# A change to a kernel

A Trainium2 kernel in Tile for eight cores. Each change is traced through the code before it is run; then its result is given, and at the end why.

## The inputs

From the reference program:

~~~python
kernel_name = 'mk_adj_preln_d2_adj_512_a450c2'
def setup_float32(seed: int = 0):
    np.random.seed(seed)
    _w = jnp.asarray
    def _rec_inputs():
        import jax
        import jax.numpy as jnp
        _gk = jax.random.key(0)
        x = -0.0002928 + 1 * jax.random.normal(jax.random.fold_in(_gk, 1), (128, 128, 512), jnp.float32)
        _a = jax.random.bernoulli(jax.random.fold_in(_gk, 2), 0.03125, (128, 128, 128))
        _a = jnp.logical_or(_a, jnp.swapaxes(_a, -1, -2))
        _a = jnp.logical_or(_a, jnp.eye(128, dtype=bool))
        _af = _a.astype(jnp.float32)
        _af = _af * jax.random.uniform(jax.random.fold_in(_gk, 3), (128, 128, 128), jnp.float32, 0.05, 1)
        adj = _af
        _nm = jnp.ones((128, 128), dtype=bool)
        nodemask = jnp.where(_nm, 1.0, 0.0).astype(jnp.float32)
        return x, adj, nodemask
    x, adj, nodemask = _rec_inputs()
    def _L0_gnn_setup():
        import jax, jax.numpy as jnp
        import numpy as np
        B, N, DIN, DOUT, K = (4, 2048, 512, 512, 3)
        key = jax.random.key(0)
        ks = jax.random.split(key, 8)
        X = jax.random.normal(ks[0], (B, N, DIN), dtype=jnp.float32)
        A = jax.random.uniform(ks[1], (B, N, N), dtype=jnp.float32)
        Wv = jax.random.normal(ks[2], (DIN, DOUT), dtype=jnp.float32) * 0.02
        bv = jax.random.normal(ks[3], (DOUT,), dtype=jnp.float32) * 0.02
        aw = jax.random.normal(ks[4], (2 * DOUT, 1), dtype=jnp.float32) * 0.05
        ab = jax.random.normal(ks[5], (1,), dtype=jnp.float32) * 0.05
        Wk = jax.random.normal(ks[6], (K, DIN, DOUT), dtype=jnp.float32) * 0.02
        bk = jax.random.normal(ks[7], (K, DOUT), dtype=jnp.float32) * 0.02
        return {'X': X, 'A': A, 'Wv': Wv, 'bv': bv, 'aw': aw, 'ab': ab, 'Wk': Wk, 'bk': bk}
    _L0_gnn_all = _L0_gnn_setup()
    _L0_gnn_in = {k: v for k, v in _L0_gnn_all.items() if k in ('Wv', 'bv', 'aw', 'ab', 'Wk', 'bk', )}
    del _L0_gnn_all
    def _L1_gnn_setup():
        import jax, jax.numpy as jnp
        import numpy as np
        B, N, IN_DIM, ATT_DIM = (2, 8192, 512, 512)
        key = jax.random.key(0)
        k1, k2, k3, k4 = jax.random.split(key, 4)
        X = jax.random.normal(k1, (B, N, IN_DIM), dtype=jnp.float32)
        adj = jax.random.uniform(k2, (B, N, N), dtype=jnp.float32)
        mask = jnp.ones((B, N), dtype=jnp.float32)
        Wqk = jax.random.normal(k3, (IN_DIM, 2 * ATT_DIM), dtype=jnp.float32) / np.sqrt(IN_DIM)
        Wv = jax.random.normal(k4, (IN_DIM, IN_DIM), dtype=jnp.float32) / np.sqrt(IN_DIM)
        return {'X': X, 'adj': adj, 'mask': mask, 'Wqk': Wqk, 'Wv': Wv}
    _L1_gnn_all = _L1_gnn_setup()
    _L1_gnn_in = {k: v for k, v in _L1_gnn_all.items() if k in ('Wqk', 'Wv', )}
    del _L1_gnn_all
    return {
        "x": x,
        "adj": adj,
        "nodemask": nodemask,
        "L0_gnn_Wv": _L0_gnn_in["Wv"],
        "L0_gnn_bv": _L0_gnn_in["bv"],
        "L0_gnn_aw": _L0_gnn_in["aw"],
        "L0_gnn_ab": _L0_gnn_in["ab"],
        "L0_gnn_Wk": _L0_gnn_in["Wk"],
        "L0_gnn_bk": _L0_gnn_in["bk"],
        "L1_gnn_Wqk": _L1_gnn_in["Wqk"],
        "L1_gnn_Wv": _L1_gnn_in["Wv"],
    }
def setup_inputs():
    return {k: jnp.asarray(v).astype(jnp.bfloat16) for k, v in setup_float32(0).items()}
~~~

## The kernel

This version passes the check below. Lines that stand in the diff are not repeated here, as marked.

~~~python
from contextlib import ExitStack
from concourse import bass, mybir
from concourse.libnrt import ArmIdentity, PhysicalAddress, get_dma_mask_from_physical
from concourse.masks import make_identity
BF = mybir.dt.bfloat16
F32 = mybir.dt.float32
ALU = mybir.AluOpType
ACT = mybir.ActivationFunctionType
AX = mybir.AxisListType
ET = mybir.EngineType
NB = 16
D = 512
# ... lines 13 to 22 stand in the diff
        "x": (c, None, None),
        "adj": (c, None, None),
        "nodemask": (c, None),
    }
def _phys_by_logical():
    phys = {}
    for k in range(512):
        a = ArmIdentity(k, n=512)
        phys[(a.node_id_4, a.logical)] = a.pa.phys
    return phys
class St:
    pass
def kernel(tc, ins, outs):
    nc = tc.nc
    x_d, adj_d, mask_d = ins["x"], ins["adj"], ins["nodemask"]
    out_d = outs[0]
    NG = len(GROUPS)
    with ExitStack() as es:
        def pool(name, bufs, **kw):
            return es.enter_context(tc.tile_pool(name=name, bufs=bufs, **kw))
        const = pool("const", 1)
        work = pool("work", 2)
        accp = pool("acc", 4, space=bass.MemoryType.PSUM)
        trp = pool("trp", 2, space=bass.MemoryType.PSUM)
        smp = pool("smp", 2, space=bass.MemoryType.PSUM)
# ... lines 48 to 117 stand in the diff
                for c in range(KC):
                    nc.tensor.matmul(pu[:, 2 * k:2 * k + 2], lhsT=wvT[:, c, k * 128:(k + 1) * 128], rhs=awr[:, c, :],
                                     start=(c == 0), stop=(c == KC - 1))
            nc.vector.tensor_copy(u[:].rearrange("p k t -> p (k t)"), pu[:, 0:8])
            pc = smp.tile([128, D], F32, name="sm")
            for t in range(2):
                for c in range(KC):
                    nc.tensor.matmul(pc[:, 0:1], lhsT=bvb[:, c, :], rhs=awbv[:, t * 4 + c:t * 4 + c + 1],
                                     start=(t == 0 and c == 0), stop=(t == 1 and c == KC - 1))
# ... lines 127 to 145 stand in the diff
            st = work.tile([128, 6], F32, name=name + "st", bufs=4)
            nc.vector.bn_stats(st[:], xin)
            nc.vector.bn_aggr(q.mv[:, b, :], st[:])
        def ln_rstd(q, name):
            n = q.n
            q.rstd = work.tile([128, GN], F32, name=name + "rs")
            nc.vector.tensor_scalar(q.rstd[:, 0:n], q.mv[:, 0:n, 1], LN_EPS, None, ALU.add)
            nc.gpsimd.tensor_tensor(q.rstd[:, 0:n], q.rstd[:, 0:n], mhalf[:, 0:n], ALU.pow)
        def ln_norm(q, xin, name):
            hs = []
            for b in range(q.n):
                h = work.tile([128, D], BF, name=name + "h", bufs=4)
                nc.vector.tensor_scalar(h[:], xin[b], q.mv[:, b, 0:1], q.rstd[:, b:b + 1], ALU.subtract, ALU.mult)
# ... lines 159 to 183 stand in the diff
            q = G[g]
            for b in range(q.n):
                xb = work.tile([128, D], F32, name="xb", bufs=4)
                nc.gpsimd.tensor_tensor(xb[:], q.x[b], bsum[:], ALU.add)
                q.xb.append(xb)
        def l0_s(g):
            q = G[g]
            n = q.n
            ps = smp.tile([128, D], F32, name="sm")
            for b in range(n):
# ... lines 194 to 227 stand in the diff
            nc.scalar.copy(q.TT[:, 0:q.n, :], ptt[:, 0:q.n, :])
        def l0_Y(g, b):
            q = G[g]
            p = accp.tile([128, D], F32, name="acc")
            for k in range(KC):
                nc.tensor.matmul(p[:], lhsT=q.hT[:, k, bs(b)], rhs=wk[2][:, k, :], start=(k == 0), stop=(k == KC - 1))
            y = work.tile([128, D], BF, name="y", bufs=4)
            nc.scalar.copy(y[:], p[:])
            q.y.append(y)
        def l0_Z(g, b):
            q = G[g]
            p = accp.tile([128, D], F32, name="acc")
            for k in range(KC):
                nc.tensor.matmul(p[:], lhsT=q.hT[:, k, bs(b)], rhs=wk[1][:, k, :], start=(k == 0), stop=False)
            nc.tensor.matmul(p[:], lhsT=q.TT[:, b, :], rhs=q.y[b][:], start=False, stop=True)
            z = work.tile([128, D], BF, name="z", bufs=4)
            nc.scalar.copy(z[:], p[:])
            q.z.append(z)
        def l0_H(g, b):
            q = G[g]
            p = accp.tile([128, D], F32, name="acc")
            for k in range(KC):
                nc.tensor.matmul(p[:], lhsT=q.hT[:, k, bs(b)], rhs=wk[0][:, k, :], start=(k == 0), stop=False)
# ... lines 251 to 258 stand in the diff
                ln_rstd(q, "b")
        def l1_norm(g):
# ... lines 261 to 290 stand in the diff
            pw = smp.tile([128, D], F32, name="sm")
            nc.tensor.transpose(pw[0:n, 0:128], q.w[:, 0:n], identf[:])
            wr = work.tile([GN, 128], F32, name="wr")
            nc.vector.scalar_tensor_tensor(wr[0:n, :], pw[0:n, 0:128], INV_SCALE, maskr[0:n, g, :], ALU.mult, ALU.mult)
            mx = work.tile([GN, 4], F32, name="mx")
# ... lines 296 to 304 stand in the diff
            pp = smp.tile([128, D], F32, name="sm")
# ... lines 306 to 318 stand in the diff
            lo, hi = G[g].s, G[g].s + G[g].n
            for wv, (s0, n) in enumerate(WAVES):
                if lo < s0 + n <= hi:
                    send(wv)
        phys_of = _phys_by_logical()
        out_v = out_d[:, :, :].rearrange("(r b) i d -> i r b d", r=8)
        out_f = out_d[:, :, :].rearrange("(r b) i d -> r (b i d)", r=8)
        def send(wv):
            s0, n = WAVES[wv]
            sem = cc.sems[wv]
            sv = xt[:, s0:s0 + n, :]
# ... lines 330 to 337 stand in the diff
                    nc.sync.dma_start(out=out_v[:, 0, s0:s0 + n, :], in_=sv)
                    cc.wait_inc(sem, inc, acquire=[recv[wv][:]])
                    if wv < DRAM_WAVES:
                        nc.sync.dma_start(out=out_f[1:8, s0 * 128 * D:(s0 + n) * 128 * D],
                                          in_=recv[wv][:].rearrange("r b i d -> r (b i d)"))
                    else:
                        for b in range(n):
                            nc.sync.dma_start(out=out_v[:, 1:8, s0 + b, :], in_=recv[wv][:, :, b, :])
                else:
                    tgt = phys_of[(arm.node_id_4, arm.logical - rank)]
                    pa = PhysicalAddress.from_phys(tgt, node_id=arm.node_id_4)
                    dst = (recv[wv][rank - 1, :, :, :].rearrange("b i d -> i b d") if wv < DRAM_WAVES
                           else recv[wv][:, rank - 1, :, :])
                    cc.remote_dma(dst, sv, remote_sem=sem, pid=pa.pnc, routing_id=pa.rid,
                                  dma_engine_mask=get_dma_mask_from_physical(arm.pa.phys, tgt))
        def prep_pool():
            nc.gpsimd.tensor_tensor(bsum[:], bk[:, 0, :], bk[:, 1, :], ALU.add)
            nc.gpsimd.tensor_tensor(bsum[:], bsum[:], bk[:, 2, :], ALU.add)
        def prep_adjm(g):
# ... lines 357 to 438 stand in the diff
~~~

## The check

Each version is built for the chip and then run in the instruction-level simulator with its race detector on. The run must end, and the outputs must be finite and agree with the reference within bounds. A version can fail by a data race, a semaphore race, a deadlock, NaN or inf, wrong values, a read of memory that it has not written, or a refusal by the build. The simulator fills memory that was never written with NaN and refuses most reads of bytes that still belong to an earlier tile. Tile gives a tile its slot at its first write; tiles of one tag take their slots in the order in which the code first writes them, while other ready work may be reordered; a deadlock over slots is found when the kernel is built.

## Change 1, to the kernel above

~~~diff
--- before.py
+++ after.py
@@ -13,10 +13,10 @@
 KC = D // 128
 LN_EPS = 1e-5
 INV_SCALE = 1.0 / (512.0 ** 0.5)
-GROUPS = [(2 * i, 2) for i in range(8)]
-WAVES = [(0, 2), (2, 2), (4, 2), (6, 2), (8, 2), (10, 2), (12, 1), (13, 1), (14, 1), (15, 1)]
-DRAM_WAVES = 3
 GN = 2
+GROUPS = [(2 * i, 2) for i in range(7)] + [(14, 1), (15, 1)]
+WAVES = [(2 * i, 2) for i in range(6)] + [(b, 1) for b in range(12, 16)]
+DRAM_WAVES = 2
 def input_shard_spec():
     c = ("core_a", "core_b", "hbm")
     return {
@@ -48,70 +48,76 @@
         dpool = pool("dland", 1, space=bass.MemoryType.DRAM)
         recv = [const.tile([128, 7, n, D], BF, name=f"recv{i}") if i >= DRAM_WAVES else
                 dpool.tile([7, n, 128, D], BF, name=f"recv{i}") for i, (s, n) in enumerate(WAVES)]
+        Mt = const.tile([128, KC, 8, 64], BF, name="Mt")
         cc = es.enter_context(tc.collective(
-            replica_groups=[list(range(8))], shared_outs=[r[:] for r in recv], sems=len(WAVES)))
+            replica_groups=[list(range(8))], shared_outs=[r[:] for r in recv] + [Mt[:]], sems=len(WAVES) + 1))
         xt = const.tile([128, NB, D], BF, name="xt")
         adj = const.tile([128, NB, 128], BF, name="adj")
         adjm = const.tile([128, NB, 128], BF, name="adjm")
         maskr = const.tile([GN, NG, 128], BF, name="maskr")
         wk = [const.tile([128, KC, D], BF, name=f"wk{i}") for i in range(3)]
         wv0 = const.tile([128, KC, D], BF, name="wv0")
-        wqk = const.tile([128, KC, 2 * D], BF, name="wqk")
+        wq = const.tile([128, KC, D], BF, name="wq")
+        wks = const.tile([64, D], BF, name="wks")
         wv1 = const.tile([128, KC, D], BF, name="wv1")
         rows = const.tile([12, 128], BF, name="rows")
         bk = const.tile([128, 3, D], BF, name="bk")
         abt = const.tile([128, 1], BF, name="abt")
         wview = lambda w: w.rearrange("(k p) c -> p k c", p=128)
         bview = lambda t, a, b: t[a:b, :, :].rearrange("b i d -> i b d")
+        sp, aq = nc.sync, nc.scalar
+        sp.dma_start(out=xt[:, 0, :], in_=x_d[0, :, :])
+        sp.dma_start(out=xt[:, 1, :], in_=x_d[1, :, :])
+        aq.dma_start(out=rows[0:8, :], in_=ins["L0_gnn_aw"][:, :].rearrange("(r c) o -> r (c o)", c=128))
+        sp.dma_start(out=wv0[:], in_=wview(ins["L0_gnn_Wv"][:, :]))
+        aq.dma_start(out=rows[8:12, :], in_=ins["L0_gnn_bv"][:].rearrange("(r c) -> r c", c=128))
+        sp.dma_start(out=wk[2][:], in_=wview(ins["L0_gnn_Wk"][2, :, :]))
+        aq.dma_start(out=abt[:], in_=ins["L0_gnn_ab"][:].partition_broadcast(128))
+        sp.dma_start(out=adj[:, 0:4, :], in_=bview(adj_d, 0, 4))
+        sp.dma_start(out=wq[:], in_=wview(ins["L1_gnn_Wqk"][:, 0:D]))
+        spid = nc.sync.partition_id()
+        sp.dma_start(out=wks[:], in_=ins["L1_gnn_Wqk"][bass.ds(spid * 64, 64), D:2 * D])
+        sp.dma_start(out=xt[:, 2:4, :], in_=bview(x_d, 2, 4))
+        sp.dma_start(out=wk[1][:], in_=wview(ins["L0_gnn_Wk"][1, :, :]))
+        sp.dma_start(out=wk[0][:], in_=wview(ins["L0_gnn_Wk"][0, :, :]))
+        sp.dma_start(out=bk[:], in_=ins["L0_gnn_bk"][:, :].partition_broadcast(128))
+        sp.dma_start(out=xt[:, 4:6, :], in_=bview(x_d, 4, 6))
+        sp.dma_start(out=adjm[:], in_=mask_d[:, :].partition_broadcast(128))
+        sp.dma_start(out=wv1[:], in_=wview(ins["L1_gnn_Wv"][:, :]))
+        sp.dma_start(out=xt[:, 6:10, :], in_=bview(x_d, 6, 10))
+        sp.dma_start(out=adj[:, 4:, :], in_=bview(adj_d, 4, NB))
+        sp.dma_start(out=xt[:, 10:NB, :], in_=bview(x_d, 10, NB))
+        for g, (s, n) in enumerate(GROUPS):
+            sp.dma_start(out=maskr[0:n, g, :], in_=mask_d[s:s + n, :])
         ident = const.tile([128, 128], BF, name="ident")
         make_identity(nc, ident[:])
         mhalf = const.tile([128, 4], F32, name="mhalf")
         nc.gpsimd.memset(mhalf[:], -0.5)
         identf = const.tile([128, 128], F32, name="identf")
-        nc.gpsimd.tensor_copy(identf[:], ident[:])
-        nc.sync.dma_start(out=xt[:, 0, :], in_=x_d[0, :, :])
-        nc.scalar.dma_start(out=wv0[:], in_=wview(ins["L0_gnn_Wv"][:, :]))
-        nc.sync.dma_start(out=xt[:, 1, :], in_=x_d[1, :, :])
-        nc.scalar.dma_start(out=rows[0:8, :], in_=ins["L0_gnn_aw"][:, :].rearrange("(r c) o -> r (c o)", c=128))
-        nc.sync.dma_start(out=rows[8:12, :], in_=ins["L0_gnn_bv"][:].rearrange("(r c) -> r c", c=128))
-        nc.sync.dma_start(out=wk[2][:], in_=wview(ins["L0_gnn_Wk"][2, :, :]))
-        nc.sync.dma_start(out=abt[:], in_=ins["L0_gnn_ab"][:].partition_broadcast(128))
-        nc.sync.dma_start(out=adj[:, 0:6, :], in_=bview(adj_d, 0, 6))
-        nc.sync.dma_start(out=wk[1][:], in_=wview(ins["L0_gnn_Wk"][1, :, :]))
-        nc.sync.dma_start(out=wqk[:], in_=wview(ins["L1_gnn_Wqk"][:, :]))
-        nc.sync.dma_start(out=wk[0][:], in_=wview(ins["L0_gnn_Wk"][0, :, :]))
-        nc.sync.dma_start(out=xt[:, 2:6, :], in_=bview(x_d, 2, 6))
-        nc.sync.dma_start(out=bk[:], in_=ins["L0_gnn_bk"][:, :].partition_broadcast(128))
-        nc.sync.dma_start(out=adjm[:], in_=mask_d[:, :].partition_broadcast(128))
-        for g, (s, n) in enumerate(GROUPS):
-            nc.sync.dma_start(out=maskr[0:n, g, :], in_=mask_d[s:s + n, :])
-        nc.sync.dma_start(out=wv1[:], in_=wview(ins["L1_gnn_Wv"][:, :]))
-        nc.sync.dma_start(out=xt[:, 6:10, :], in_=bview(x_d, 6, 10))
-        nc.sync.dma_start(out=adj[:, 6:, :], in_=bview(adj_d, 6, NB))
-        nc.sync.dma_start(out=xt[:, 10:NB, :], in_=bview(x_d, 10, NB))
         awbv = const.tile([128, 12], BF, name="awbv")
         u = const.tile([128, KC, 2], BF, name="u")
         c0 = const.tile([128, 2], F32, name="c0")
         bsum = const.tile([128, D], F32, name="bsum")
-        M = const.tile([128, KC, D], BF, name="M")
-        def transpose_w(wt, cofs, dst):
+        bs = lambda b: slice(b * 128, (b + 1) * 128)
+        def transpose_w(wt, dst):
             for half in range(2):
                 p = trp.tile([128, 2, KC, 128], BF, name="tr")
                 for ci in range(2):
                     cch = half * 2 + ci
                     for k in range(KC):
-                        nc.tensor.transpose(p[:, ci, k, :], wt[:, k, cofs + cch * 128:cofs + (cch + 1) * 128], ident[:])
-                nc.scalar.copy(dst[:, half * 2:half * 2 + 2, :], p[:].rearrange("p a k c -> p a (k c)"))
+                        nc.tensor.transpose(p[:, ci, k, :], wt[:, k, cch * 128:(cch + 1) * 128], ident[:])
+                (nc.scalar.copy if half == 0 else nc.vector.tensor_copy)(
+                    dst[:, half * 2:half * 2 + 2, :], p[:].rearrange("p a k c -> p a (k c)"))
         def prep_u1():
             pt = trp.tile([128, 1024], BF, name="tr")
             nc.tensor.transpose(pt[:, 0:12], rows[:, :], ident[0:12, 0:12])
             nc.vector.tensor_copy(awbv[:], pt[:, 0:12])
-            wvT = work.tile([128, KC, D], BF, name="ahT")
-            transpose_w(wv0, 0, wvT)
-            bvb = work.tile([128, KC, 128], BF, name="ez")
+            wvT = work.tile([128, KC, D], BF, name="wT", bufs=1)
+            transpose_w(wv0, wvT)
+            return wvT
+        def prep_u2(wvT):
+            bvb = work.tile([128, KC, 128], BF, name="bvb", bufs=1)
             nc.vector.tensor_copy(bvb[:], awbv[:, 8:12].unsqueeze(2).to_broadcast([128, KC, 128]))
-            return wvT, bvb
-        def prep_u2(wvT, bvb):
             awr = awbv[:, 0:8].rearrange("p (t k) -> p k t", t=2)
             pu = smp.tile([128, D], F32, name="sm")
             for k in range(KC):
@@ -127,19 +133,30 @@
             nc.vector.tensor_tensor(c0[:, 0:1], pc[:, 0:1], abt[:], ALU.add)
             nc.vector.tensor_scalar(c0[:, 1:2], c0[:, 0:1], 0.2, None, ALU.mult)
         def prep_M1():
-            wqT = work.tile([128, KC, D], BF, name="bhT")
-            wkT = work.tile([128, KC, D], BF, name="bhT")
-            transpose_w(wqk, 0, wqT)
-            transpose_w(wqk, D, wkT)
+            wqT = work.tile([128, KC, D], BF, name="wT", bufs=1)
+            transpose_w(wq, wqT)
+            p = trp.tile([128, KC, 64], BF, name="tr")
+            for k in range(KC):
+                nc.tensor.transpose(p[:, k, :], wks[:, k * 128:(k + 1) * 128], ident[0:64, 0:64])
+            wkT = work.tile([128, KC, 64], BF, name="wksT", bufs=1)
+            nc.scalar.copy(wkT[:], p[:])
             return wqT, wkT
         def prep_M2(wqT, wkT):
-            for k in range(KC):
-                p = accp.tile([128, D], F32, name="acc")
+            p = accp.tile([128, KC, 64], F32, name="acc")
+            for k in range(KC):
                 for a in range(KC):
-                    nc.tensor.matmul(p[:], lhsT=wqT[:, a, k * 128:(k + 1) * 128], rhs=wkT[:, a, :],
+                    nc.tensor.matmul(p[:, k, :], lhsT=wqT[:, a, k * 128:(k + 1) * 128], rhs=wkT[:, a, :],
                                      start=(a == 0), stop=(a == KC - 1))
-                nc.scalar.copy(M[:, k, :], p[:])
-        bs = lambda b: slice(b * 128, (b + 1) * 128)
+            mine = work.tile([128, KC, 64], BF, name="mine", bufs=1)
+            nc.scalar.copy(mine[:], p[:])
+            sem = cc.sems[len(WAVES)]
+            inc = cc.remote_dma_broadcast_einops(Mt[:], mine[:], remote_sem=sem, repeat="R p k c -> S p k R c")
+            cc.wait_inc(sem, inc, acquire=[Mt[:]])
+        G = [St() for _ in range(NG)]
+        for g, (s, n) in enumerate(GROUPS):
+            G[g].s, G[g].n = s, n
+            G[g].x = [xt[:, s + b, :] for b in range(n)]
+            G[g].x1, G[g].t, G[g].xb, G[g].y, G[g].z = [], [], [], [], []
         def ln_stats(q, b, xin, name):
             if b == 0:
                 q.mv = work.tile([128, GN, 2], F32, name=name + "mv")
@@ -159,25 +176,20 @@
                 hs.append(h)
             return hs
         def tr(hs, name):
-            n = len(hs)
             hT = work.tile([128, KC, GN * 128], BF, name=name + "hT")
-            p = trp.tile([128, 2, KC, 128], BF, name="tr")
-            for b in range(n):
+            for b in range(len(hs)):
+                p = trp.tile([128, KC, 128], BF, name="tr")
                 for k in range(KC):
-                    nc.tensor.transpose(p[:, b, k, :], hs[b][:, k * 128:(k + 1) * 128], ident[:])
-                nc.scalar.activation(hT[:, :, b * 128:(b + 1) * 128], p[:, b, :, :], ACT.Relu)
+                    nc.tensor.transpose(p[:, k, :], hs[b][:, k * 128:(k + 1) * 128], ident[:])
+                nc.scalar.activation(hT[:, :, bs(b)], p[:], ACT.Relu)
             return hT
-        G = [St() for _ in range(NG)]
-        for g, (s, n) in enumerate(GROUPS):
-            G[g].s, G[g].n = s, n
-            G[g].x = [xt[:, s + b, :] for b in range(n)]
-            G[g].x1, G[g].xb, G[g].y, G[g].z = [], [], [], []
-        def l0_ln(g):
+        def l0_ln1(g):
             q = G[g]
             for b in range(q.n):
                 ln_stats(q, b, q.x[b], "a")
             ln_rstd(q, "a")
-            q.h = ln_norm(q, q.x, "a")
+        def l0_ln2(g):
+            G[g].h = ln_norm(G[g], G[g].x, "a")
         def l0_tr(g):
             G[g].hT = tr(G[g].h, "a")
         def l0_xb(g):
@@ -194,34 +206,45 @@
                 for k in range(KC):
                     nc.tensor.matmul(ps[:, 2 * b:2 * b + 2], lhsT=q.hT[:, k, bs(b)], rhs=u[:, k, :],
                                      start=(k == 0), stop=(k == KC - 1))
-            sT = work.tile([128, GN, 2], BF, name="s")
-            nc.vector.tensor_copy(sT[:, 0:n, :], ps[:, 0:2 * n].rearrange("p (b t) -> p b t", t=2))
-            q.sT = sT
+            q.ps = ps
+        def l0_s2(g):
+            q = G[g]
+            n = q.n
+            pv = q.ps[:, 0:2 * n].rearrange("p (b t) -> p b t", t=2)
+            q.sj = work.tile([128, GN], BF, name="sj")
+            nc.vector.tensor_copy(q.sj[:, 0:n], pv[:, :, 0])
+            q.si = work.tile([128, 2, GN], F32, name="si")
+            nc.vector.tensor_scalar(q.si[:, 0, 0:n], pv[:, :, 1], c0[:, 0:1], None, ALU.add)
+            nc.vector.tensor_scalar(q.si[:, 1, 0:n], q.si[:, 0, 0:n], 0.2, None, ALU.mult)
         def l0_pre(g):
             q = G[g]
             n = q.n
-            pre = smp.tile([128, GN, 128], F32, name="sm")
-            for b in range(n):
-                nc.tensor.matmul(pre[:, b, :], lhsT=q.sT[:, b, 0:1].to_broadcast([128, 128]), rhs=ident[:], start=True, stop=False)
-                nc.tensor.matmul(pre[:, b, :], lhsT=ident[:], rhs=q.sT[:, b, 1:2].to_broadcast([128, 128]), start=False, stop=True)
-            ez = work.tile([128, GN, 128], BF, name="ez")
-            nc.scalar.activation(ez[:, 0:n, :], pre[:, 0:n, :], ACT.Exp, bias=c0[:, 0:1])
-            ez2 = work.tile([128, GN, 128], BF, name="ez2")
-            nc.scalar.activation(ez2[:, 0:n, :], pre[:, 0:n, :], ACT.Exp, bias=c0[:, 1:2], scale=0.2)
+            pre = smp.tile([128, 4, 128], F32, name="sm")
+            for b in range(n):
+                nc.tensor.matmul(pre[:, b, :], lhsT=q.sj[:, b:b + 1].to_broadcast([128, 128]), rhs=ident[:],
+                                 start=True, stop=True)
+            q.ez = work.tile([128, GN, 128], BF, name="ez")
+            q.ez2 = work.tile([128, GN, 128], BF, name="ez2")
+            for b in range(n):
+                nc.scalar.activation(q.ez[:, b, :], pre[:, b, :], ACT.Exp, bias=q.si[:, 0, b:b + 1])
+                nc.scalar.activation(q.ez2[:, b, :], pre[:, b, :], ACT.Exp, bias=q.si[:, 1, b:b + 1], scale=0.2)
+        def l0_T(g):
+            q = G[g]
+            n = q.n
+            ez, ez2 = q.ez, q.ez2
             al = work.tile([128, GN, 128], BF, name="al")
             nc.vector.tensor_tensor(ez[:, 0:n, :], ez[:, 0:n, :], ez2[:, 0:n, :], ALU.max)
-            nc.vector.tensor_tensor(al[:, 0:n, :], ez[:, 0:n, :], adj[:, q.s:q.s + n, :], ALU.mult)
             rs = work.tile([128, GN], F32, name="rs")
-            nc.vector.tensor_reduce(rs[:, 0:n], al[:, 0:n, :], AX.X, ALU.add)
-            nc.vector.tensor_scalar(rs[:, 0:n], rs[:, 0:n], 1e-12, None, ALU.add)
+            for b in range(n):
+                nc.vector.tensor_tensor_reduce(al[:, b, :], ez[:, b, :], adj[:, q.s + b, :], 1.0, 1e-12,
+                                               ALU.mult, ALU.add, rs[:, b:b + 1])
             nc.vector.reciprocal(rs[:, 0:n], rs[:, 0:n])
-            T = work.tile([128, GN, 128], BF, name="T")
-            for b in range(n):
-                nc.vector.tensor_scalar(T[:, b, :], al[:, b, :], rs[:, b:b + 1], None, ALU.mult)
-            q.T = T
+            q.T = work.tile([128, GN, 128], BF, name="T")
+            for b in range(n):
+                nc.vector.tensor_scalar(q.T[:, b, :], al[:, b, :], rs[:, b:b + 1], None, ALU.mult)
         def l0_TT(g):
             q = G[g]
-            ptt = trp.tile([128, 8, 128], BF, name="tr")
+            ptt = trp.tile([128, KC, 128], BF, name="tr")
             for b in range(q.n):
                 nc.tensor.transpose(ptt[:, b, :], q.T[:, b, :], ident[:])
             q.TT = work.tile([128, GN, 128], BF, name="TT")
@@ -251,8 +274,11 @@
             nc.tensor.matmul(p[:], lhsT=q.TT[:, b, :], rhs=q.z[b][:], start=False, stop=True)
             t = work.tile([128, D], BF, name="t", bufs=3)
             nc.vector.tensor_tensor(t[:], p[:], q.xb[b][:], ALU.add)
+            q.t.append(t)
+        def l0_x1(g, b):
+            q = G[g]
             x1 = work.tile([128, D], BF, name="x1", bufs=6)
-            nc.vector.tensor_tensor(x1[:], t[:], q.x[b], ALU.max)
+            nc.vector.tensor_tensor(x1[:], q.t[b][:], q.x[b], ALU.max)
             q.x1.append(x1)
             ln_stats(q, b, x1[:], "b")
             if b == q.n - 1:
@@ -261,30 +287,31 @@
             G[g].h2 = ln_norm(G[g], [t[:] for t in G[g].x1], "b")
         def l1_tr(g):
             G[g].h2T = tr(G[g].h2, "b")
-        def l1_G(g):
+        def l1_G(g, half):
             q = G[g]
             w = q.n * 128
-            per = D // w
-            q.GT = work.tile([128, KC, GN * 128], BF, name="GT")
-            for e0 in range(0, KC, per):
-                p = accp.tile([128, per, w], F32, name="acc")
-                for e in range(per):
-                    for k in range(KC):
-                        nc.tensor.matmul(p[:, e, :], lhsT=M[:, k, (e0 + e) * 128:(e0 + e + 1) * 128], rhs=q.h2T[:, k, 0:w],
-                                         start=(k == 0), stop=(k == KC - 1))
-                nc.scalar.copy(q.GT[:, e0:e0 + per, 0:w], p[:])
+            if half == 0:
+                q.GT = work.tile([128, KC, GN * 128], BF, name="GT")
+            p = accp.tile([128, 2, w], F32, name="acc")
+            e0 = half * 2
+            for e in range(2):
+                for k in range(KC):
+                    nc.tensor.matmul(p[:, e, :], lhsT=Mt[:, k, 2 * (e0 + e):2 * (e0 + e) + 2, :].rearrange("p r c -> p (r c)"),
+                                     rhs=q.h2T[:, k, 0:w], start=(k == 0), stop=(k == KC - 1))
+            nc.scalar.copy(q.GT[:, e0:e0 + 2, 0:w], p[:])
         def l1_S(g):
             q = G[g]
             n = q.n
-            pS = smp.tile([128, GN, 128], F32, name="sm")
+            pS = smp.tile([128, 4, 128], F32, name="sm")
             for b in range(n):
                 for e in range(KC):
                     nc.tensor.matmul(pS[:, b, :], lhsT=q.GT[:, e, bs(b)], rhs=q.h2T[:, e, bs(b)],
                                      start=(e == 0), stop=(e == KC - 1))
-            sm = work.tile([128, GN, 128], F32, name="sm_")
-            nc.vector.tensor_tensor(sm[:, 0:n, :], pS[:, 0:n, :], adjm[:, q.s:q.s + n, :], ALU.mult)
+            sm = work.tile([128, GN, 128], BF, name="sm_")
             q.w = work.tile([128, GN], F32, name="w")
-            nc.vector.tensor_reduce(q.w[:, 0:n], sm[:, 0:n, :], AX.X, ALU.add)
+            for b in range(n):
+                nc.vector.tensor_tensor_reduce(sm[:, b, :], pS[:, b, :], adjm[:, q.s + b, :], 1.0, 0.0,
+                                               ALU.mult, ALU.add, q.w[:, b:b + 1])
         def l1_pw(g):
             q = G[g]
             n = q.n
@@ -296,9 +323,12 @@
             nc.vector.tensor_reduce(mx[0:n, 0:1], wr[0:n, :], AX.X, ALU.max, negate=True)
             er = work.tile([GN, 128], F32, name="er")
             nc.scalar.activation(er[0:n, :], wr[0:n, :], ACT.Exp, bias=mx[0:n, 0:1], accum_out=mx[0:n, 1:2])
-            nc.vector.reciprocal(mx[0:n, 2:3], mx[0:n, 1:2])
-            nc.vector.tensor_scalar(er[0:n, :], er[0:n, :], mx[0:n, 2:3], None, ALU.mult)
-            q.er = er
+            q.er, q.mx = er, mx
+        def l1_sf(g):
+            q = G[g]
+            n = q.n
+            nc.vector.reciprocal(q.mx[0:n, 2:3], q.mx[0:n, 1:2])
+            nc.vector.tensor_scalar(q.er[0:n, :], q.er[0:n, :], q.mx[0:n, 2:3], None, ALU.mult)
         def l1_pp(g):
             q = G[g]
             n = q.n
@@ -306,13 +336,13 @@
             nc.tensor.transpose(pp[:, 0:n], q.er[0:n, :], identf[0:n, 0:n])
             q.p = work.tile([128, GN], F32, name="p")
             nc.vector.tensor_copy(q.p[:, 0:n], pp[:, 0:n])
-        def l1_v_mm(g, b):
+        def l1_v(g, b):
             q = G[g]
             p = accp.tile([128, D], F32, name="acc")
             for k in range(KC):
                 nc.tensor.matmul(p[:], lhsT=q.h2T[:, k, bs(b)], rhs=wv1[:, k, :], start=(k == 0), stop=(k == KC - 1))
             return p
-        def l1_v_out(g, b, p):
+        def l1_out(g, b, p):
             q = G[g]
             nc.vector.scalar_tensor_tensor(q.x[b], p[:], q.p[:, b:b + 1], q.x1[b][:], ALU.mult, ALU.add)
         def sends(g):
@@ -330,8 +360,6 @@
             for arm in tc.SwitchCoreId([ET.Pool, ET.SP]):
                 rank = arm.logical % 8
                 if rank == 0:
-                    if wv == 0:
-                        cc.wait_entry_barrier(synchronizes=[r[:] for r in recv])
                     inc = 0
                     for r in range(1, 8):
                         inc += bin(get_dma_mask_from_physical(phys_of[(arm.node_id_4, arm.logical + r)], arm.pa.phys)).count("1")
@@ -357,82 +385,163 @@
             q = G[g]
             sl = slice(q.s, q.s + q.n)
             nc.gpsimd.tensor_tensor(adjm[:, sl, :], adj[:, sl, :], adjm[:, sl, :], ALU.mult)
-        def v_pair(g, b):
-            l1_v_out(g, b, l1_v_mm(g, b))
-        with tc.manual_schedule(engines={ET.PE}):
-            l0_ln(0)
-            up = prep_u1()
+        with tc.manual_schedule(engines={ET.PE, ET.DVE, ET.Activation, ET.Pool}):
+            def step(g, p, nxs, y=True):
+                if y:
+                    l0_Y(g, 0)
+                    l0_TT(g)
+                    l0_Y(g, 1)
+                l1_tr(p)
+                for nx in nxs:
+                    l0_ln1(nx)
+                l0_Z(g, 0)
+                l1_G(p, 0)
+                for nx in nxs:
+                    l0_ln2(nx)
+                l1_G(p, 1)
+                l0_Z(g, 1)
+                l1_S(p)
+                for nx in nxs:
+                    l0_tr(nx)
+                l0_H(g, 0)
+                l1_pw(p)
+                for nx in nxs:
+                    l0_s(nx)
+                l0_x1(g, 0)
+                l1_sf(p)
+                for nx in nxs:
+                    l0_s2(nx)
+                l0_H(g, 1)
+                l0_x1(g, 1)
+                for nx in nxs:
+                    l0_pre(nx)
+                v0 = l1_v(p, 0)
+                v1 = l1_v(p, 1)
+                l1_pp(p)
+                for nx in nxs:
+                    l0_T(nx)
+                l1_norm(g)
+                l1_out(p, 0, v0)
+                l1_out(p, 1, v1)
+                for nx in nxs:
+                    l0_xb(nx)
+                    prep_adjm(nx)
+                sends(p)
+            l0_ln1(0)
+            l0_ln2(0)
+            wvT = prep_u1()
+            nc.gpsimd.tensor_copy(identf[:], ident[:])
             l0_tr(0)
-            prep_u2(*up)
             l0_Y(0, 0)
+            prep_u2(wvT)
             l0_s(0)
+            l0_s2(0)
             l0_Y(0, 1)
             l0_pre(0)
+            l0_ln1(1)
+            l0_T(0)
+            l0_ln2(1)
+            mt = prep_M1()
+            l0_tr(1)
+            prep_M2(*mt)
+            l0_s(1)
+            l0_s2(1)
+            l0_Y(1, 0)
+            l0_Y(1, 1)
+            l0_TT(0)
             prep_pool()
-            l0_ln(1)
             l0_xb(0)
-            mt = prep_M1()
+            l0_Z(0, 0)
+            l0_pre(1)
+            l0_Z(0, 1)
+            l0_T(1)
+            l0_H(0, 0)
+            l0_x1(0, 0)
+            l0_TT(1)
+            l0_H(0, 1)
+            l0_x1(0, 1)
+            l0_ln1(2)
+            l1_norm(0)
+            l0_ln2(2)
             prep_adjm(0)
-            l0_tr(1)
-            l0_TT(0)
-            l0_Z(0, 0)
-            l0_Z(0, 1)
-            l0_s(1)
-            l0_H(0, 0)
-            l0_H(0, 1)
-            l0_pre(1)
-            l1_norm(0)
             l0_xb(1)
             prep_adjm(1)
-            prep_M2(*mt)
-            for g in range(1, NG):
-                p1 = g - 1
-                nx = g + 1 if g + 1 < NG else None
-                l0_Y(g, 0)
-                l0_Y(g, 1)
-                l0_TT(g)
-                l1_tr(p1)
-                l0_Z(g, 0)
-                if nx is not None:
-                    l0_ln(nx)
-                    l1_G(p1)
-                    l0_Z(g, 1)
-                    l1_S(p1)
-                    l0_tr(nx)
-                    l0_H(g, 0)
-                    l1_pw(p1)
-                    l0_s(nx)
-                    l0_H(g, 1)
-                    l0_pre(nx)
-                    l1_norm(g)
-                    l0_xb(nx)
-                    prep_adjm(nx)
-                    v0 = l1_v_mm(p1, 0)
-                    l1_pp(p1)
-                    l1_v_out(p1, 0, v0)
-                    v_pair(p1, 1)
-                    sends(p1)
-                else:
-                    l0_Z(g, 1)
-                    l0_H(g, 0)
-                    l0_H(g, 1)
-                    l1_G(p1)
-                    l1_norm(g)
-                    v0 = l1_v_mm(p1, 0)
-                    l1_S(p1)
-                    l1_tr(g)
-                    v1 = l1_v_mm(p1, 1)
-                    l1_pw(p1)
-                    l1_G(g)
-                    l1_pp(p1)
-                    l1_v_out(p1, 0, v0)
-                    l1_v_out(p1, 1, v1)
-                    sends(p1)
-                    l1_S(g)
-                    v0 = l1_v_mm(g, 0)
-                    l1_pw(g)
-                    v1 = l1_v_mm(g, 1)
-                    l1_pp(g)
-                    l1_v_out(g, 0, v0)
-                    l1_v_out(g, 1, v1)
-                    sends(g)
+            l0_Z(1, 0)
+            l0_Z(1, 1)
+            l0_tr(2)
+            l0_s(2)
+            l0_s2(2)
+            l1_tr(0)
+            l0_H(1, 0)
+            l0_x1(1, 0)
+            l1_G(0, 0)
+            l0_pre(2)
+            l1_G(0, 1)
+            l0_H(1, 1)
+            l0_T(2)
+            l1_S(0)
+            l0_x1(1, 1)
+            v0 = l1_v(0, 0)
+            l1_pw(0)
+            v1 = l1_v(0, 1)
+            l1_sf(0)
+            l1_norm(1)
+            l0_xb(2)
+            prep_adjm(2)
+            l0_Y(2, 0)
+            l1_pp(0)
+            l1_out(0, 0, v0)
+            l1_out(0, 1, v1)
+            sends(0)
+            l0_TT(2)
+            l0_Y(2, 1)
+            step(2, 1, [3], y=False)
+            step(3, 2, [4])
+            step(4, 3, [5])
+            step(5, 4, [6])
+            step(6, 5, [7, 8])
+            A, B, p = 7, 8, 6
+            l0_Y(A, 0)
+            l0_TT(A)
+            l0_Y(B, 0)
+            l0_TT(B)
+            l0_Z(A, 0)
+            l1_tr(p)
+            l0_H(A, 0)
+            l0_x1(A, 0)
+            l1_norm(A)
+            l0_Z(B, 0)
+            l1_G(p, 0)
+            l1_G(p, 1)
+            l0_H(B, 0)
+            l1_S(p)
+            l0_x1(B, 0)
+            l1_tr(A)
+            v0 = l1_v(p, 0)
+            l1_pw(p)
+            l1_G(A, 0)
+            l1_G(A, 1)
+            l1_norm(B)
+            l1_sf(p)
+            v1 = l1_v(p, 1)
+            l1_pp(p)
+            l1_out(p, 0, v0)
+            l1_out(p, 1, v1)
+            sends(p)
+            l1_tr(B)
+            l1_S(A)
+            l1_G(B, 0)
+            l1_pw(A)
+            l1_G(B, 1)
+            l1_sf(A)
+            va = l1_v(A, 0)
+            l1_S(B)
+            l1_pp(A)
+            l1_out(A, 0, va)
+            sends(A)
+            l1_pw(B)
+            vb = l1_v(B, 0)
+            l1_sf(B)
+            l1_pp(B)
+            l1_out(B, 0, vb)
+            sends(B)
~~~

### Trace

1. Hunks in order.
- Header: `GROUPS` becomes seven pairs plus (14,1) and (15,1), so NG goes from 8 to 9. `WAVES` is six pairs and four singles. `DRAM_WAVES` goes from 3 to 2.
- Buffers: `Mt` is new and is a shared out; there is one more semaphore. `wqk` is split into `wq` and `wks`. Loads are reordered.
- Prep: `transpose_w` loses its offset. New tags are `wT`, `bvb`, `wksT` and `mine`, each with bufs=1. M is built as a 64-column shard per core and broadcast.
- `tr`: one `tr` PSUM tile per batch item; `hT` is still in tag `ahT`/`bhT`.
- Layer 0: `l0_ln`, `l0_s` and `l0_pre` are split. The i term moves into the bias `si`.
- Layer 1: `l1_G` is split into halves, `l1_S` uses a fused reduce, and `l1_sf` is split off.
- `send`: `cc.wait_entry_barrier` is removed.
- Schedule: manual on PE, DVE, Activation and Pool, with `step(g, p, nxs)` and a two-group tail.

2. Space. Growth is from `recv2` moving into SBUF (14336 bytes), so the total is formed.
- Const: recv 4×14336 + 4×7168 = 86016; Mt 4096; xt 16384; adj and adjm 8192; maskr 2304; wk 12288; wv0, wq and wv1 12288; wks 1024; bk 3072; bsum 2048; identities 768; small tiles about 416. The sum is 148896.
- Work: xb 8192; wT 4096; bvb, wksT and mine 2048; ah, ahT, bh and bhT 16384; ez, ez2, al, T and TT 5120; y and z 8192; t 3072; x1 6144; GT 4096; sm_, wr and er 3072; small tiles about 896. The sum is 61312.
- The total is 210208 against about 208 KiB, the usable figure the Trainium skill gives on its SBUF page. It fits by about 2,600 bytes.

3. Are the new names written before they are read? `wq` and `wks` are filled on the SP queue. `wks` takes rows `spid*64` to `spid*64+63`, at most 511. `Mt[:, k, r, :]` holds column block r, and `l1_G` reads blocks 2e and 2e+1 for the 128 columns of e, so the order matches a concatenation over ranks. `identf` is copied before `l1_pw`. `bs` is now defined before `tr` uses it. These close.

4. M shard in one bank: `p[:, k, :]` for four k, each with start at a=0. Groups run one after another, k=0 finishing before k=1 starts. The PSUM page says that `first_mm` clears only bits, not data, so the finished columns stay. This closes.

5. The removed entry barrier. Previously rank 0 alone called it, before receiving. Now every core issues `remote_dma_broadcast_einops` and then `cc.wait_inc(sem, inc, acquire=[Mt[:]])` on its own semaphore. Whether the remote call waits for the entry barrier by itself is not shown, and the Trainium skill does not say. This stays open and carries little weight.

6. Layer 0 arithmetic. `si[:,0]` = s_i + c0, and `si[:,1]` is 0.2 of that. The first Exp gives exp(s_j+s_i+c0); the second, with `scale=0.2`, gives exp of 0.2 times the same sum. The max of the two is the leaky form. The row sum starts at 1e-12, as the removed add did. The numbers agree.

7. Slots of the single-buffer tags. `wT`: `wvT` is last read by the `pu` matmuls in `prep_u2`, which the code places before `prep_M1` writes `wqT`. There is no cycle. `y` with 4 slots: Y(0,0), Y(0,1), Y(1,0), Y(1,1), and Y(2,0) only after Z(0,·). `x1` has 6 slots, for at most three pairs. These hold.

8. Slots of `ahT`. `hT = work.tile([128, KC, GN * 128], BF, name=name + "hT")` names no bufs, so it takes 2 from `work = pool("work", 2)`. Start: hT(0) and hT(1) take the slots; hT(2) is written after `l0_H(0, 1)`, the last reader of hT(0). In `step(2, 1, [3], y=False)`, hT(3) replaces hT(1), whose last reader `l0_H(1, 1)` is earlier. In `step(5, 4, [6])`, hT(6) replaces hT(4). With one next group, two slots suffice.

9. Last call: `step(6, 5, [7, 8])`. Does `for nx in nxs: l0_tr(nx)` fit? On entry hT(6) is live and hT(5) has ended with `l0_H(5, 1)`. The Relu in `l0_tr(7)` writes hT(7) into hT(5)'s slot. The Relu in `l0_tr(8)` writes hT(8) and needs hT(6)'s slot. hT(6) is read by `l0_H(6, 0)` and by `l0_H(6, 1)`, through `lhsT=q.hT[:, k, bs(b)], rhs=wk[0][:, k, :]`. Both stand after the `l0_tr` loop.

10. Could that be only a delay? PE is in `manual_schedule`, so its order is the code's: transposes of 7 and 8, H(6,0), the `l1_pw(5)` transpose, `l0_s(7)`, `l0_s(8)`, and only then `l0_H(6, 1)`. The matmuls of `l0_s(8)` read `lhsT=q.hT[:, k, bs(b)]` of group 8, so they need the Relu on Activation. That Relu needs hT(6) released. The release needs `l0_H(6, 1)`, which stands behind `l0_s(8)` on PE. The cycle closes: PE on Activation, Activation on the slot, the slot on PE.

11. Can another slot serve? hT(7) is needed by `l0_Y(A, 0)`, `l0_Z(A, 0)` and `l0_H(A, 0)` in the tail, so it is not free either. Three live tiles share two slots: 6, 7 and 8. The `n = 1` of groups 7 and 8 does not help, since each allocates the full `GN * 128` width in its own slot.

12. Remaining tags in the same call. `ah` has 4 slots and gets two tiles. `sj`, `si`, `ez` and `ez2` get two tiles each, with group 6's already consumed by `l0_pre(6)` (`sj`, `si`) and `l0_T(6)` (`ez`, `ez2`). For `sm`, ps(7) and ps(8) fill both slots until `l0_s2` reads them, with no other `sm` tile between. These do not add a cycle.

13. Weighing. Step 10's cycle depends on no timing: PE order is fixed and the tag has two slots. Slot deadlocks are found when the kernel is built, ahead of any question over the entry barrier. The forecast is a deadlock over `ahT` in `step(6, 5, [7, 8])`.

Verdict before the run: it deadlocks (chance of passing: 4 in 100).

### Result

The version deadlocked.

~~~text
concourse.bass_interp.DeadlockException: Deadlock detected!
Tile ahT_5022 (needed by I-5028, InstActivation from kernel.py::184) is waiting for a slot of tag 'ahT' (without tag= or offset=, a tile's tag is its name) of pool 'work' (bufs=2); all of that tag's slots are held by ahT_4100, ahT_5015.
If the tiles on a line above must be live at the same time, raise bufs= for their tag or give some of them another tag.
Core 0, ins I-5044, InstActivation from kernel.py::325 deadlocked waiting for instruction I-5028, InstActivation from kernel.py::184 to start in instruction I-5044
Core 0, ins I-5051, InstMatmult from kernel.py::207 deadlocked waiting for instruction I-5028, InstActivation from kernel.py::184 to complete in instruction I-5051
Core 0, ins I-5052, InstMatmult from kernel.py::207 deadlocked waiting for instruction I-5028, InstActivation from kernel.py::184 to complete in instruction I-5052
Core 0, ins I-5052, InstMatmult from kernel.py::207 deadlocked waiting for instruction I-5051, InstMatmult from kernel.py::207 to start in instruction I-5052
Core 0, ins I-5053, InstMatmult from kernel.py::207 deadlocked waiting for instruction I-5052, InstMatmult from kernel.py::207 to start in instruction I-5053
Core 0, ins I-5061, InstReciprocal from kernel.py::330 deadlocked waiting for instruction I-5044, InstActivation from kernel.py::325 to complete in instruction I-5061
Core 0, ins I-5062, InstTensorScalarPtr from kernel.py::331 deadlocked waiting for instru
~~~

## Trying a fix

Step 10 found this fault. In the message, ahT_5022 is hT(8), its first write I-5028 is the Relu of `l0_tr(8)`, and ahT_4100 and ahT_5015 are hT(6) and hT(7). I-5051 to I-5053 are the `l0_s(8)` matmuls. The repair must put `l0_H(6, 1)` ahead of `l0_tr(8)`.

~~~diff
--- before.py
+++ after.py
@@ -402,16 +402,20 @@
                 l0_Z(g, 1)
                 l1_S(p)
-                for nx in nxs:
+                for nx in nxs[:1]:
                     l0_tr(nx)
                 l0_H(g, 0)
                 l1_pw(p)
-                for nx in nxs:
+                for nx in nxs[:1]:
                     l0_s(nx)
                 l0_x1(g, 0)
                 l1_sf(p)
-                for nx in nxs:
+                for nx in nxs[:1]:
                     l0_s2(nx)
                 l0_H(g, 1)
                 l0_x1(g, 1)
+                for nx in nxs[1:]:
+                    l0_tr(nx)
+                    l0_s(nx)
+                    l0_s2(nx)
                 for nx in nxs:
                     l0_pre(nx)
~~~

hT(7) takes the slot of hT(5), and hT(8) is written only after `l0_H(6, 1)` has read hT(6), so two `ahT` slots suffice. Calls with one next group keep their order. No space is added, and the other tags, counted in code order, stay within their slots: `T`, `TT`, `ez` and `si` reach two. A pass is likely. The main risk left is the removed `cc.wait_entry_barrier`, which the deadlock could have hidden. Chance of passing: 77 in 100.

The patched version passed the check.

The run confirms that two `ahT` slots suffice once `l0_tr(8)` follows `l0_H(6, 1)`; it was made in the simulator, not on a chip. "The repair must put" is too strong: a third slot for `ahT` alone, 2048 bytes, would also break the cycle and fits step 2's spare of about 2,600. The line that makes the tile also serves `bhT`, so a plain `bufs=3` there would take 4096 bytes and would not fit. By step 10, moving only `l0_s(8)` and, after it, `l0_s2(8)` behind `l0_H(6, 1)` would break the cycle too. None of these was run. The patch cures the fault for the check. It gives up placing group 8's transposes and scores ahead of `l0_H(6, 1)`.

## Why change 1 failed

When all slots of a tag are held, the first write of a new tile waits for the last use of the tile whose slot it takes. That is a deadlock when the last use stands, on an engine kept in code order, behind an instruction that needs the new tile. The rule comes from the slot count and the fixed PE order. Before the change each loop pass prepared one next group, `nx = g + 1`, so two `hT` tiles were live, and two slots held them.

On a chip. The build stops while the instructions are being ordered, so no program exists and nothing reaches a chip.

The trace in hindsight. The forecast was right, by the true cause. Steps 8 to 11 decided it and hold: the slot lives were run call by call, and step 10 closed the loop. Step 2's sum recounts to 148896 + 61312 = 210208, leaving about 2,600. Its account of the growth is incomplete: besides `recv2`, the new tags `wT`, `bvb`, `wksT` and `mine` add 6144 bytes, which the sum does count. Step 5 left the removed `cc.wait_entry_barrier` open. The first build stopped before anything could test it. The patched version lacks that call too and passed the simulator, which leaves the chip unsettled.

To carry over. When a change keeps more tiles of a tag live, as when a loop over next groups goes from one to two entries, count each tag's live tiles against its bufs. Then check whether the last reader of the oldest tile stands, on an engine kept in code order, behind an instruction that needs the newest, directly or through other instructions.
